# A change to a kernel

A Trainium2 kernel in raw Bass. Each change is traced through the code before it is run; then its result is given, and at the end why.

## The inputs

From the reference program:

~~~python
kernel_name = 'mk_vit_tower_d1_tok_img768_r4_cbe535'
~~~

The reference program's inputs, by name, type and shape:

~~~text
x: float32 [64, 3, 224, 224]
L0_tok_decode_weights: float32 [196, 192, 256]
L0_tok_decode_biases: float32 [196, 192]
L0_tok_merge_weights: float32 [196, 3]
L0_tok_merge_biases: float32 [196]
L0_attn_Wq: float32 [192, 768]
L0_attn_Wk: float32 [192, 768]
L0_attn_Wv: float32 [192, 384]
L0_attn_Wg: float32 [192, 384]
L0_attn_Wo: float32 [384, 192]
L0_attn_gn_weight: float32 [384]
L0_attn_gn_bias: float32 [384]
L0_ffn_switch_w: float32 [192, 8]
L0_ffn_switch_b: float32 [8]
L0_ffn_w1: float32 [8, 192, 768]
L0_ffn_b1: float32 [8, 768]
L0_ffn_w2: float32 [8, 768, 192]
L0_ffn_b2: float32 [8, 192]
~~~

## The kernel

This version passes the check below. Parts that the changes do not touch are left out, as marked.

~~~python
from contextlib import ExitStack
import numpy as np
import concourse.bass as bass
from concourse import mybir
ALU = mybir.AluOpType
ACT = mybir.ActivationFunctionType
AX = mybir.AxisListType
F32 = mybir.dt.float32
I32 = mybir.dt.int32
U32 = mybir.dt.uint32
BF16 = mybir.dt.bfloat16
B = 64
C = 3
N = 196
PD = 256
D = 192
H = 6
DQK = 128
DV = 64
E = 8
F = 768
HALF = N // 2
KC = PD // 128
DC = 96
ND = D // DC
NP = H // 2
NT = 2 * B
PAIRS = B // 2
TOKENS = B * N
CAP = int(1.25 * TOKENS / E)
EPS = 1e-5
RING = 7
# ... lines 33 to 38 stand in the diff
SLOTS = 4
NG += -NG % SLOTS
ROW = D + 4
EMPTY = 16384.0
PSTEPS = 28
ISTEPS = 14
TRIES = 2 * SLOTS - 1
PROUNDS = PSTEPS // TRIES
EARLY = PROUNDS + ISTEPS // TRIES
ROUNDS_OF_GROUPS = NG // SLOTS
FIXES = -(-EARLY * SLOTS // (ROUNDS_OF_GROUPS - EARLY))
assert FIXES <= SLOTS and FIXES * (ROUNDS_OF_GROUPS - EARLY) == EARLY * SLOTS
def constants():
    f = np.float32
    pos = np.arange(N, dtype=f)
    half = DQK // 2
    inv = (f(1.0) / f(10000.0) ** (np.arange(half, dtype=f) / f(half))).astype(f)
    angle = pos[:, None] * inv[None, :]
    zeta = (np.arange(half, dtype=f) + f(half)) / f(DQK)
    cos_t = np.zeros((128, 2, N), f)
    sin_t = np.zeros((128, 2, N), f)
    for k, sign in enumerate((1.0, -1.0)):
        decay = zeta[None, :] ** (f(sign) * pos[:, None] / f(512.0))
        c = (np.cos(angle) * decay).T.astype(f)
        s = (np.sin(angle) * decay).T.astype(f)
        cos_t[:, k] = np.concatenate([c, c])
        sin_t[:, k] = np.concatenate([-s, s])
    gam = np.array([1.0 - 2.0 ** (-(5 + h)) for h in range(H)], dtype=f)
    diff = pos[:, None] - pos[None, :]
    dm = gam[:, None, None] ** np.maximum(diff, 0)[None] * (diff >= 0).astype(f)[None]
    row = np.maximum(dm.sum(-1, keepdims=True), 1e-6)
    dm = (dm / np.sqrt(row) * DQK ** -0.5).astype(f)
    dmt = dm.transpose(2, 0, 1)
    mask = np.concatenate([dmt[:HALF], dmt[HALF:, :, HALF:]], axis=2)
    blk = np.zeros((128, 128), f)
    blk[:64, :64] = blk[64:, 64:] = 1.0 / 64
    steps = np.zeros((PSTEPS + ISTEPS,), f)
    steps[:PSTEPS] = 0.5 ** np.arange(1, PSTEPS + 1)
    steps[PSTEPS:] = 2.0 ** np.arange(ISTEPS - 1, -1, -1)
    tid = (np.arange(NT)[None, :] * HALF + np.arange(HALF)[:, None]).astype(f)
    NK = -(-TOKENS // G)
    fill = np.zeros((128, 2 * ROW), f)
    fill[:, ROW - 1] = fill[:, 2 * ROW - 1] = EMPTY
    regs = (np.arange(E) * REGION).astype(f)
    return {
        "c_cos": cos_t.reshape(128, -1), "c_sin": sin_t.reshape(128, -1),
        "c_mask": np.ascontiguousarray(mask).reshape(HALF, -1),
        "c_block": blk, "c_ident": np.eye(128, dtype=f),
        "c_before": np.triu(np.ones((HALF, HALF), f), 1),
        "c_steps": np.broadcast_to(steps, (HALF, PSTEPS + ISTEPS)).copy(),
        "c_tid": tid,
        "c_region": np.broadcast_to(regs, (HALF, E)).copy(),
        "c_expert": np.broadcast_to(np.tile(np.arange(E, dtype=f), 4), (HALF, 4 * E)).copy(),
        "c_fill": fill,
        "c_sizes": np.broadcast_to(np.arange(NK, dtype=f) * G, (E, NK)).reshape(1, -1).copy(),
        "c_upto": np.tril(np.ones((E, E), f)).reshape(1, -1),
        "c_group": np.arange(NG, dtype=f).reshape(1, -1),
# ... lines 96 to 108 left out
    def link(self, ins, alone=None):
# ... lines 110 to 114 left out
def later(r):
    return not isinstance(r, int) or r > 0
# ... lines 117 to 125 left out
def tokenize(nc, a, h_dram, bias_dram, xT):
    with ExitStack() as ctx:
        def sb(name, shape, dt=F32):
            return ctx.enter_context(nc.sbuf_tensor("tok_" + name, shape, dt))
        def sem(name):
            return ctx.enter_context(nc.semaphore(name))
# ... lines 132 to 145 left out
        ident = sb("ident", [128, 128])
# ... lines 147 to 151 left out
        banks = [ctx.enter_context(nc.psum_tensor(f"tok{i}", [128, 512], F32)) for i in range(8)]
# ... lines 153 to 157 left out
        h_out = [sem(f"tok_h_out{s}") for s in range(RING)]
# ... lines 159 to 165 left out
        block = ctx.enter_context(nc.Block())
        @block.sync
        def _(sp):
# ... lines 169 to 172 left out
            def load(j, s):
                sp.dma_start(patches[:, s], a["patches"][bass.ds(j, 1)].rearrange("o p x -> (o p) x")).then_inc(pair_in[s], 16)
            def load_bias(j, s):
                sp.dma_start(brow[:, s], bias_dram[bass.ds(j, 1)]).then_inc(brow_in[s], 16)
            def store(j, s):
                sp.dma_start(h_dram[bass.ds(j, 1)].rearrange("o u b f -> (o u b) f"), hs[:, s]).then_inc(h_out[s], 16)
            load(0, 0)
            sp.dma_start(ident[:], a["c_ident"]).then_inc(const_in, 16)
# ... lines 181 to 197 left out
            for s in range(RING):
                sp.wait_ge(h_out[s], 16 * ROUNDS)
# ... lines 200 to 204 left out
        def _(act):
            act.wait_ge(const_in, 32)
            act.wait_ge(setup, 2)
            def scale_first_channel(r, s):
                act.wait_ge(pair_in[s], r * 16 + 16)
                for u in range(2):
                    ins = act.activation(mix[:, s, u], pix[:, s, u, 0], ACT.Copy,
                                         scale=mwb[:, bass.ds(r * (RING * 2 * C) + (s * 2 + u) * C, 1)])
                ins.then_inc(scaled, 1)
            def copy_h(r, s):
                act.wait_ge(multiplied, r * RING + (s + 1))
                if later(r):
                    act.wait_ge(h_out[s], r * 16)
# ... lines 218 to 221 left out
            def copy_xt(r, s):
                act.wait_ge(turned, r * RING + (s + 1))
                for c in range(ND):
                    src = banks[TB[s]][0:DC, c * 128:(c + 1) * 128].rearrange("p (u b) -> p u b", u=2)
                    dst = xT.rearrange("p b c (u i) -> p c u b i", u=2)[:, c, :, :, bass.ds(r * RING + s, 1)]
                    ins = act.activation(dst.rearrange("p u b o -> p u (b o)"), src, ACT.Copy)
                ins.then_inc(xt_copied, 1)
            def step(r, s):
                scale_first_channel(r, s)
                if later(r) or s >= 1:
                    copy_h(*before(r, s, 1))
                if later(r) or s >= 2:
                    root(*before(r, s, 2))
                if later(r) or s >= 4:
# ... lines 236 to 248 left out
        def _(dve):
# ... lines 250 to 258 left out
            def merge_channels(r, s):
                dve.wait_ge(scaled, r * RING + (s + 1))
                for c in range(1, C):
                    for u in range(2):
                        ins = dve.scalar_tensor_tensor(
                            out=mix[:, s, u], in0=pix[:, s, u, c],
                            scalar=mwb[:, bass.ds(r * (RING * 2 * C) + (s * 2 + u) * C + c, 1)],
# ... lines 266 to 280 left out
            def step(r, s):
                merge_channels(r, s)
                if later(r) or s >= 1:
                    count(*before(r, s, 1))
                if later(r) or s >= 2:
# ... lines 286 to 297 left out
        def _(pe):
            pe.wait_ge(const_in, 32)
            pe.wait_ge(setup, 2)
            def product(r, s):
                pe.wait_ge(mixed, r * RING + (s + 1))
                if later(r) or s >= back(HB, s):
# ... lines 304 to 312 left out
            def turn(r, s):
                pe.wait_ge(normed, r * RING + (s + 1))
                if later(r) or s >= back(TB, s):
                    pe.wait_ge(xt_copied, r * RING + (s + 1 - back(TB, s)))
                for c in range(ND):
                    ins = pe.transpose(banks[TB[s]][0:DC, c * 128:(c + 1) * 128], xn[:, s, c * DC:(c + 1) * DC], ident[:])
                ins.then_inc(turned, 1)
            def step(r, s):
                product(r, s)
                if later(r) or s >= 3:
# ... lines 323 to 331 left out
class Plan:
    def __init__(self, ctx, nc, a):
        def sb(name, shape, dt=F32):
            return ctx.enter_context(nc.sbuf_tensor("plan_" + name, shape, dt))
# ... lines 336 to 353 left out
def plan_groups(dve, chain, plan, over, below, past, count, groups):
# ... lines 355 to 357 left out
    chain.link(dve.tensor_tensor(over, kept[:].unsqueeze(2).broadcast_to([1, E, NK]), plan.sizes[:], ALU.is_gt))
    chain.link(dve.tensor_reduce(ng[:], over, AX.X, ALU.add))
    chain.link(dve.tensor_tensor(below, plan.upto[:], ng[:].unsqueeze(1).broadcast_to([1, E, E]), ALU.mult))
    chain.link(dve.tensor_reduce(cum[:], below, AX.X, ALU.add))
    chain.link(dve.tensor_tensor(past, number[:].unsqueeze(2).broadcast_to([1, NG, E]),
                                 cum[:].unsqueeze(1).broadcast_to([1, NG, E]), ALU.is_ge))
    chain.link(dve.tensor_reduce(g_e[:], past, AX.X, ALU.add))
    chain.link(dve.tensor_tensor(past, past, ng[:].unsqueeze(1).broadcast_to([1, NG, E]), ALU.mult))
    chain.link(dve.tensor_reduce(first[:], past, AX.X, ALU.add))
    chain.link(dve.tensor_tensor(first[:], number[:], first[:], ALU.subtract))
    chain.link(dve.tensor_scalar(valid[:], g_e[:], float(E), float(G), ALU.is_lt, ALU.mult))
# ... lines 369 to 373 left out
def attend(nc, a, h_dram, z_dram, xT, prob, count, groups):
    with ExitStack() as ctx:
        def sb(name, shape, dt=F32):
            return ctx.enter_context(nc.sbuf_tensor("att_" + name, shape, dt))
        def sem(name):
            return ctx.enter_context(nc.semaphore(name))
        wq = sb("wq", [DC, ND, H * DQK])
        wk = sb("wk", [DC, ND, H * DQK])
        wv = sb("wv", [DC, ND, H * DV])
        wg = sb("wg", [DC, ND, H * DV])
# ... lines 384 to 386 left out
        sw = sb("sw", [DC, ND, E])
# ... lines 388 to 392 left out
        ident = sb("ident2", [128, 128])
# ... lines 394 to 396 left out
        plan = Plan(ctx, nc, a)
        expert = sb("expert", [HALF, 4, E])
        x = sb("x", [DC, 2, ND, N])
# ... lines 400 to 417 left out
        xf = sb("xf", [HALF, 4, D])
        xfT = sb("xfT", [DC, 2, ND, N])
# ... lines 420 to 428 left out
        qk_bank = [ctx.enter_context(nc.psum_tensor(f"qk{i}", [128, 512], F32)) for i in range(3)]
        s_bank = [ctx.enter_context(nc.psum_tensor(f"s{i}", [128, 512], F32)) for i in range(2)]
        o_bank = ctx.enter_context(nc.psum_tensor("o_bank", [128, 512], F32))
        ma = ctx.enter_context(nc.psum_tensor("ma", [128, 512], F32))
        mb = ctx.enter_context(nc.psum_tensor("mb", [128, 512], F32))
        v_weights_in, qk_weights_in, weights_in = sem("v_weights_in"), sem("qk_weights_in"), sem("weights_in")
# ... lines 435 to 446 left out
        xf_ready, xf_turned, xfT_copied = sem("xf_ready"), sem("xf_turned"), sem("xfT_copied")
# ... lines 448 to 452 left out
        block = ctx.enter_context(nc.Block())
        qk_loads = [(wq, "Wq"), (wk, "Wk"), (cos_t, "c_cos"), (sin_t, "c_sin")]
        loads = [(wg, "Wg"), (wo, "Wo"), (gnw, "gn_w"), (gnb, "gn_b"),
                 (sw, "sw"), (swb, "sb"), (mask, "c_mask"),
                 (block64, "c_block"), (ident, "c_ident"), (earlier, "c_before"), (tid, "c_tid"),
                 (expert, "c_expert"), (count, "c_region")]
        QK_IN, ALL_IN = 16 * len(qk_loads), 16 * len(loads)
        def two(t):
            return t.unsqueeze(1).broadcast_to([128, 2, N])
        def mark_empty(queue, experts_of_queue):
            queue.wait_ge(plan_in, 16 * len(plan.loads))
            queue.wait_ge(ends_ready, 1)
            for e in experts_of_queue:
                end = queue.value_load(plan.ends[0:1, e:e + 1], min_val=0, max_val=ZROWS - G)
                queue.dma_start(z_dram[bass.ds(end, G)].rearrange("(t p) f -> p t f", t=2), plan.fill[:]).then_inc(filled, 16)
        @block.sync
        def _(sp):
            def load_x(b, i):
                sp.dma_start(x[:, i], xT[:, bass.ds(b, 1)].rearrange("p o c n -> p (o c) n")).then_inc(x_in[i], 16)
            def load_residual(p):
                for i in range(2):
                    sp.dma_start(hres[:, i * 2:i * 2 + 2],
                                 h_dram[:, :, bass.ds(p * 2 + i, 1)].rearrange("q t i f -> q t (i f)")).then_inc(res_in, 16)
# ... lines 476 to 478 left out
            for k, (t, name) in enumerate(qk_loads + loads):
                dst = t[:] if len(t.shape) == 2 else t[:].rearrange("p x y -> p (x y)")
                src = a[name] if len(a[name].shape) == 2 else a[name].rearrange("p x y -> p (x y)")
                sp.dma_start(dst, src).then_inc(qk_weights_in if k < len(qk_loads) else weights_in, 16)
# ... lines 483 to 501 left out
        def _(pe):
            pe.wait_ge(v_weights_in, 16)
            def product(out, lhs, rhs):
                for c in range(ND):
                    ins = pe.matmul(out, lhs(c), rhs(c), start=(c == 0), stop=(c == ND - 1))
# ... lines 507 to 515 left out
            def gates(p, i, part):
                pe.wait_ge(v_copied, (p * 2 + i) * 2 + (part + 1))
                bank = (ma, mb)[part]
                for n, m in enumerate(((0, 1), (2,))[part]):
                    ins = product(bank[:, n * N:(n + 1) * N], lambda c: wg[:, c, m * 128:(m + 1) * 128],
                                  lambda c: x[:, i, c])
                ins.then_inc(g_made, 1)
            def project(p, i, n):
                b = p * 2 + i
                if later(b) or n >= 3:
# ... lines 526 to 532 left out
            def scores(p, i, hp):
                b = p * 2 + i
                pe.wait_ge(qk_rotated, b * 6 + (2 * hp + 2))
                for j in range(2):
                    h = 2 * hp + j
                    if later(b) or h >= 2:
# ... lines 539 to 543 left out
            def outputs(p, i, hp):
                b = p * 2 + i
                pe.wait_ge(s_decayed, b * 6 + (2 * hp + 2))
                if later(b) or hp >= 1:
                    pe.wait_ge(o_copied, b * 3 + hp)
                for j in range(2):
                    h = 2 * hp + j
                    at = slice(j * DV, (j + 1) * DV)
                    pe.matmul(o_bank[at, 0:N], v[:, i, 0, h * DV:(h + 1) * DV], sm[:, h, 0:N], start=True, stop=False)
                    ins = pe.matmul(o_bank[at, HALF:N], v[:, i, 1, h * DV:(h + 1) * DV], sm[:, h, N:N + HALF],
# ... lines 554 to 560 left out
            def project_out(tail, par, i, *free):
                bank = (ma, mb)[i]
                pe.wait_ge(gated_ready, tail + 1)
                pe.wait_ge(*free)
                for t in range(2):
                    for m in range(NP):
                        ins = pe.matmul(bank[0:HALF, t * D:(t + 1) * D], cc[:, par, i, m, t * HALF:(t + 1) * HALF],
                                        wo[:, m], start=(m == 0), stop=(m == NP - 1))
                ins.then_inc(wo_made, 1)
            def turn(tail, i, *free):
                bank = (mb, ma)[i]
                pe.wait_ge(xf_ready, tail * 2 + (i + 1))
                pe.wait_ge(*free)
                for c in range(ND):
                    for t in range(2):
                        ins = pe.transpose(bank[0:DC, c * N + t * HALF:c * N + (t + 1) * HALF],
                                           xf[:, i * 2 + t, c * DC:(c + 1) * DC], ident[0:HALF, 0:HALF])
                ins.then_inc(xf_turned, 1)
            def logits(tail):
                pe.wait_ge(xfT_copied, tail * 2 + 2)
                for t in range(4):
                    for c in range(ND):
                        ins = pe.matmul(ma[0:HALF, t * E:(t + 1) * E],
                                        xfT[:, t // 2, c, t % 2 * HALF:(t % 2 + 1) * HALF], sw[:, c],
                                        start=(c == 0), stop=(c == ND - 1))
                ins.then_inc(z_made, 1)
            def prefix(tail):
                pe.wait_ge(chosen_ready, tail + 1)
                pe.matmul(mb[0:HALF, 0:5 * E], earlier[:], chosen[:].rearrange("p t e -> p (t e)"), start=True, stop=False)
                for t in range(4):
                    ins = pe.matmul(mb[0:HALF, (t + 1) * E:5 * E], ones[:],
                                    chosen[:, t].unsqueeze(1).broadcast_to([HALF, 4 - t, E]), start=False, stop=(t == 3))
                ins.then_inc(prefix_made, 1)
            def finish(p, i, hp, what):
                if i == 1:
                    what(p, 0, hp)
                elif later(p):
                    what(p - 1, 1, hp)
            def first_image(p, par):
                b = p * 2
                tail, routing = later(p), later(p) and later(p - 1)
# ... lines 602 to 608 left out
                if not tail:
                    pe.wait_ge(weights_in, ALL_IN)
# ... lines 611 to 634 left out
            def second_image(p, par):
                b = p * 2 + 1
                tail, routing = later(p), later(p) and later(p - 1)
# ... lines 638 to 657 left out
            def pair(p, par):
                first_image(p, par)
                second_image(p, par)
            pair(0, 0)
            pair(1, 1)
            with pe.Fori(1, PAIRS // 2) as r:
                for par in range(2):
                    pair(r * 2 + par, par)
# ... lines 666 to 680 left out
        def _(act):
            def copy_outputs(p, par, i, hp):
                act.wait_ge(o_made, (p * 2 + i) * 3 + (hp + 1))
                if i == 0 and hp == 0 and later(p) and later(p - 1):
                    act.wait_ge(wo_made, (p - 1) * 2)
                act.activation(cc[:, par, i, hp], o_bank[:, 0:N], ACT.Copy).then_inc(o_copied, 1)
            def copy_xfT(tail, i):
                act.wait_ge(xf_turned, tail * 2 + (i + 1))
                act.activation(xfT[:, i].rearrange("p c n -> p (c n)"), (mb, ma)[i][0:DC, 0:ND * N],
                               ACT.Copy).then_inc(xfT_copied, 1)
# ... lines 691 to 693 left out
            def swap(b, n):
                act.wait_ge(qk_made, b * 6 + (n + 1))
                if later(b) or n >= 3:
# ... lines 697 to 705 left out
            def half_tanh(p, par, i, part):
                act.wait_ge(g_made, (p * 2 + i) * 2 + (part + 1))
                if later(p) and later(p - 1):
# ... lines 709 to 718 left out
            def finish(p, par, i, hp):
                if i == 1:
                    copy_outputs(p, par, 0, hp)
                elif later(p):
                    copy_outputs(p - 1, 1 - par, 1, hp)
            def image(p, par, i):
                b = p * 2 + i
                routing = i == 0 and later(p) and later(p - 1)
# ... lines 727 to 736 left out
                if i == 1 and later(p):
# ... lines 738 to 750 left out
            def pair(p, par):
                image(p, par, 0)
                image(p, par, 1)
            pair(0, 0)
            pair(1, 1)
            with act.Fori(1, PAIRS // 2) as r:
                for par in range(2):
                    pair(r * 2 + par, par)
# ... lines 759 to 769 left out
        def _(pool):
            def rotate(b, n):
# ... lines 772 to 775 left out
                if later(b):
                    pool.wait_ge(s_made, b * 6 - (4 - n // 2 * 2))
                pool.tensor_tensor(rot[:, n], straight[:, n % 3], swapped[:, n % 3], ALU.add).then_inc(qk_rotated, 1)
            def dispatch(tail):
                pool.wait_ge(slots_ready, tail + 1).then_inc(alone, 1)
                for t in range(4):
                    pool.indirect_dma_start(z_dram, bass.IndirectOffsetOnAxis(ap=slot_i[:, t:t + 1], axis=0),
                                            row[:, t], None).then_inc(rows_out, 16)
            def pair(p):
                for n in range(2 * NP):
                    rotate(p * 2, n)
                if later(p) and later(p - 1):
# ... lines 788 to 791 left out
            pair(0)
            pair(1)
            with pool.Fori(2, PAIRS) as p:
                pair(p)
# ... lines 796 to 799 left out
        def _(dve):
# ... lines 801 to 808 left out
            def scale_groupnorm(tail):
# ... lines 810 to 815 left out
                chain.link(dve.tensor_tensor(ga[:], gy[:], gnw[:].unsqueeze(1).broadcast_to(wide), ALU.mult))
                chain.link(dve.tensor_tensor(gb[:], gg[:, 0], ga[:], ALU.mult))
                dve.tensor_tensor(gb[:], gnb[:].unsqueeze(1).broadcast_to(wide), gb[:], ALU.subtract).then_inc(scale_ready, 1)
# ... lines 819 to 834 left out
            def straighten(p, i, n):
                b = p * 2 + i
                dve.wait_ge(qk_swapped, b * 6 + (n + 1))
                if later(b) or n >= 3:
# ... lines 839 to 841 left out
            def decay(p, i, hp):
                b = p * 2 + i
                for j in range(2):
                    h = 2 * hp + j
                    dve.wait_ge(s_made, b * 6 + (h + 1))
                    if later(b):
# ... lines 848 to 861 left out
            def add_residual(tail, i):
                if i == 0:
                    dve.wait_ge(res_in, tail * 32 + 32)
                    if later(tail):
                        dve.wait_ge(rows_out, tail * 64)
                dve.wait_ge(wo_made, tail * 2 + (i + 1))
                at = slice(i * 2, i * 2 + 2)
                dve.tensor_tensor(row[:, at, 0:D], (ma, mb)[i][0:HALF, 0:2 * D].rearrange("p (t f) -> p t f", t=2),
                                  hres[:, at], ALU.add).then_inc(res_added, 1)
# ... lines 871 to 878 left out
            def second_layernorm(tail):
# ... lines 880 to 883 left out
                for t in range(4):
                    ins = dve.tensor_scalar(xf[:, t], row[:, t, 0:D], lmv[:, t, 0:1], ly[:, t:t + 1],
# ... lines 886 to 888 left out
            def shift_logits(tail):
# ... lines 890 to 893 left out
                dve.tensor_tensor(z[:], z[:], zmax[:].unsqueeze(2).broadcast_to(wide), ALU.subtract).then_inc(z_shifted, 1)
            def route_tokens(tail):
# ... lines 896 to 900 left out
                dve.tensor_tensor(chosen[:, 0:4], expert[:], route[:].unsqueeze(2).broadcast_to(wide),
# ... lines 902 to 906 left out
                dve.tensor_tensor(prob.rearrange("p e t -> p t e")[:, bass.ds(tail * 4, 4), :], chosen[:, 0:4],
                                  row[:, :, D + 2:D + 3].broadcast_to(wide), ALU.mult)
                chain.link(dve.tensor_copy(row[:, :, D + 3], tid[:, bass.ds(tail * 4, 4)]))
            def place_tokens(tail):
                dve.wait_ge(prefix_made, tail + 1)
                free = count[:].unsqueeze(1).broadcast_to([HALF, 4, E])
# ... lines 913 to 918 left out
            def first_image(p, par):
                tail, routing = later(p), later(p) and later(p - 1)
# ... lines 921 to 924 left out
                else:
                    dve.wait_ge(weights_in, ALL_IN)
# ... lines 927 to 946 left out
            def second_image(p, par):
                tail = later(p)
# ... lines 949 to 966 left out
                    row_statistics(p - 1)
                    second_layernorm(p - 1)
            def pair(p, par):
                first_image(p, par)
                second_image(p, par)
            pair(0, 0)
            pair(1, 1)
            with dve.Fori(1, PAIRS // 2) as r:
                chain.enter(r - 1, PER_ROUND)
                for par in range(2):
                    pair(r * 2 + par, par)
            chain.leave(PAIRS // 2 - 1)
            decay(PAIRS - 1, 1, 2)
            shift_logits(PAIRS - 2)
            route_tokens(PAIRS - 2)
            output_statistics(PAIRS - 1, 1, 1)
            prepare_statistics()
            read_group_statistics(PAIRS - 1)
            scale_groupnorm(PAIRS - 1)
            place_tokens(PAIRS - 2)
            gate_outputs(PAIRS - 1, 1)
            for i in range(2):
                add_residual(PAIRS - 1, i)
            row_statistics(PAIRS - 1)
            second_layernorm(PAIRS - 1)
            shift_logits(PAIRS - 1)
            route_tokens(PAIRS - 1)
            place_tokens(PAIRS - 1)
            dve.memset(plan.ends[:, E:E + 1], E * REGION)
            dve.tensor_copy(plan.ends[:, 0:E], count[0:1]).then_inc(ends_ready, 1)
            dve.wait_ge(plan_in, 16 * len(plan.loads))
            scratch = [straight[0:1, i].rearrange("p j n -> p (j n)") for i in range(2)]
            scratch.append(swapped[0:1].rearrange("p i j n -> p (i j n)"))
            plan_groups(dve, chain, plan,
                        scratch[0][:, 0:E * plan.NK].rearrange("p (e k) -> p e k", e=E),
                        scratch[1][:, 0:E * E].rearrange("p (e k) -> p e k", e=E),
                        scratch[2][:, 0:NG * E].rearrange("p (g e) -> p g e", e=E), count, groups)
PER_ROUND = 96
def experts(nc, a, z_dram, limits_dram, prob, groups, out):
    with ExitStack() as ctx:
        def sb(name, shape, dt=F32):
            return ctx.enter_context(nc.sbuf_tensor("ffn_" + name, shape, dt))
        def sem(name):
# ... lines 1010 to 1023 stand in the diff
        y = sb("y", [128, S, T, D])
        token = sb("token", [128, S, T], U32)
        above = sb("above", [128, S, T])
        same = sb("same", [128, S, T])
        mine = sb("mine", [128, S, T])
        rest = sb("rest", [128, S, T])
        ident = sb("ident", [128, 128])
        fix_rows = sb("fix_rows", [128, FIXES, T, ROW])
        fix_lim = sb("fix_lim", [128, FIXES, 2])
        fix_kept = sb("fix_kept", [128, FIXES, T])
        fix_same = sb("fix_same", [128, FIXES, T])
        fix_xf = sb("fix_xf", [128, FIXES, T, D])
        fix_y = sb("fix_y", [128, FIXES, T, D])
        fix_token = sb("fix_token", [128, FIXES, T], U32)
        steps = sb("steps", [HALF, PSTEPS + ISTEPS])
        tid = sb("tid", [HALF, NT])
        ones = sb("ones", [HALF, HALF], BF16)
        hit = sb("hit", [HALF, E, NT], BF16)
        twos = sb("twos", [HALF, E, NT // 2], BF16)
        fours = sb("fours", [HALF, E, NT // 4], BF16)
        unlike = sb("unlike", [HALF, E, NT])
        late = sb("late", [HALF, E, NT])
        hits = sb("hits", [HALF, E])
        limit = sb("limit", [HALF, E, 2])
        trial = sb("trial", [HALF, E])
        good = sb("good", [HALF, E])
        short = sb("short", [HALF, E])
        SPAN = 16
        total = ctx.enter_context(nc.psum_tensor("total", [128, 512], F32))
        h_bank = [ctx.enter_context(nc.psum_tensor(f"ffn_h{i}", [128, 512], F32)) for i in range(3)]
        o_bank = [ctx.enter_context(nc.psum_tensor(f"ffn_o{i}", [128, 512], F32)) for i in range(2)]
        x_bank = [ctx.enter_context(nc.psum_tensor(f"ffn_x{i}", [128, 512], F32)) for i in range(2)]
        ident_in = sem("ident_in")
        rows_in = [sem(f"ffn_rows_in{s}") for s in range(S)]
        weights_in = [sem(f"ffn_weights_in{s}") for s in range(S)]
        xf_made, xf_turned, xfT_copied = sem("ffn_xf_made"), sem("ffn_xf_turned"), sem("ffn_xfT_copied")
        h_made, h_active, o_made = sem("ffn_h_made"), sem("ffn_h_active"), sem("ffn_o_made")
        o_read, y_made = sem("ffn_o_read"), sem("ffn_y_made")
        y_out = [sem(f"ffn_y_out{s}") for s in range(S)]
        chain_sem, alone = sem("ffn_chain"), sem("ffn_alone")
        block = ctx.enter_context(nc.Block())
        lim_in = [sem(f"lim_in{s}") for s in range(S)]
        fix_in = [sem(f"fix_in{j}") for j in range(FIXES)]
        fix_out = [sem(f"fix_out{j}") for j in range(FIXES)]
        fix_made, tables_in, ones_made = sem("fix_made"), sem("search_tables_in"), sem("search_ones")
# ... lines 1069 to 1074 stand in the diff
        def _(sp):
            def load(g, s):
# ... lines 1077 to 1083 stand in the diff
            def load_limit(g, s):
                e = sp.value_load(groups[0:1, bass.ds(g, 1), 0], min_val=0, max_val=E - 1)
                sp.dma_start(lim[:, s], limits_dram[bass.ds(e, 1)].broadcast_to([128, 2])).then_inc(lim_in[s], 16)
            def load_fix(f, j):
                e = sp.value_load(groups[0:1, bass.ds(f, 1), 0], min_val=0, max_val=E - 1)
                r = sp.value_load(groups[0:1, bass.ds(f, 1), 1], min_val=0, max_val=ZROWS - G)
                sp.dma_start(fix_rows[:, j], z_dram[bass.ds(r, G)].rearrange("(t p) f -> p t f", p=128)).then_inc(fix_in[j], 16)
                sp.dma_start(fix_lim[:, j], limits_dram[bass.ds(e, 1)].broadcast_to([128, 2])).then_inc(fix_in[j], 16)
            def free_slot(i, s):
                sp.wait_ge(y_made, i * S + (s + 1 - S))
            load(0, 0)
            sp.dma_start(ident[:], a["c_ident"]).then_inc(ident_in, 16)
            sp.dma_start(steps[:], a["c_steps"]).then_inc(tables_in, 16)
            sp.dma_start(tid[:], a["c_tid"]).then_inc(tables_in, 16)
            for s in range(1, S):
                load(s, s)
            with sp.Fori(1, EARLY) as i:
                for s in range(S):
                    free_slot(i, s)
                    load(i * S + s, s)
            for s in range(S - 1):
                free_slot(EARLY, s)
                load(EARLY * S + s, s)
            sp.wait_ge(limits_ready, EARLY - PROUNDS)
            sp.dma_start(limits_dram.rearrange("e x -> (e x)").unsqueeze(0),
                         limit[0:1].rearrange("p e x -> p (e x)")).then_inc(limits_out, 16)
            sp.wait_ge(limits_out, 16)
            for s in range(S):
                load_limit(EARLY * S + s, s)
            free_slot(EARLY, S - 1)
            load(EARLY * S + S - 1, S - 1)
            for j in range(FIXES):
                load_fix(j, j)
            with sp.Fori(EARLY + 1, ROUNDS_OF_GROUPS) as i:
                for s in range(S):
                    free_slot(i, s)
                    load(i * S + s, s)
                    load_limit(i * S + s, s)
                    if s < FIXES:
                        sp.wait_ge(fix_made, i * FIXES + (s + 1 - (EARLY + 1) * FIXES))
                        load_fix(i * FIXES + (s - EARLY * FIXES), s)
        @block.vector
        def _(dve):
            chain = Chain(dve, chain_sem)
            wide = [HALF, E, NT]
            def normalize(i, s):
                dve.wait_ge(rows_in[s], i * 16 + 16)
                for t in range(T):
                    ins = dve.tensor_scalar(xf[:, s, t], rows[:, s, t, 0:D], rows[:, s, t, D:D + 1],
                                            rows[:, s, t, D + 1:D + 2], ALU.subtract, ALU.mult)
                ins.then_inc(xf_made, 1)
            def number_tokens(i, s):
                if later(i):
                    dve.wait_ge(y_out[s], i * (T * 16))
                return dve.tensor_copy(token[:, s], rows[:, s, :, D + 3])
            def weigh(i, s):
# ... lines 1140 to 1147 left out
                chain.link(dve.tensor_tensor(rest[:, s], p, mine[:, s], ALU.subtract))
                for t in range(T):
                    ins = dve.scalar_tensor_tensor(out=base[:, s, t], in0=xf[:, s, t], scalar=rest[:, s, t:t + 1],
                                                   in1=rows[:, s, t, 0:D], op0=ALU.mult, op1=ALU.add)
                chain.link(ins)
            def combine(i, s, weight, rest):
                dve.wait_ge(o_made, group_of(i, s) + 1)
                src = o_bank[s % 2][:, 0:T * D].rearrange("p (t f) -> p t f", t=T)
                dve.tensor_tensor(made[:, s], src, b2[:, s].unsqueeze(1).broadcast_to([128, T, D]),
                                  ALU.add).then_inc(o_read, 1)
                dve.wait_ge(o_read, group_of(i, s) + 1)
                for t in range(T):
                    ins = dve.scalar_tensor_tensor(out=y[:, s, t], in0=made[:, s, t], scalar=weight(t),
                                                   in1=rest(t), op0=ALU.mult, op1=ALU.add)
# ... lines 1162 to 1171 left out
            def try_limit(k, phase):
                step = steps[:, bass.ds(k, 1)]
                chain.link(dve.tensor_scalar(trial[:], limit[:, :, phase], step, None, ALU.add))
                table, op = ((prob, ALU.is_ge), (late[:], ALU.is_lt))[phase]
                fold_hits(dve.tensor_tensor(hit[:], table, trial[:].unsqueeze(2).broadcast_to(wide), op))
# ... lines 1177 to 1180 left out
            def judge(k, phase):
# ... lines 1182 to 1186 left out
                chain.link(dve.scalar_tensor_tensor(out=limit[:, :, phase], in0=good[:], scalar=steps[:, bass.ds(k, 1)],
# ... lines 1188 to 1201 left out
            def settle_ties():
                fold_hits(dve.tensor_tensor(hit[:], prob, limit[:, :, 0:1].broadcast_to(wide), ALU.is_gt))
                sum_hits(PSTEPS)
                chain.link(dve.tensor_scalar(short[:], hits[:], -1.0, float(CAP), ALU.mult, ALU.add))
                chain.link(dve.tensor_tensor(unlike[:], prob, limit[:, :, 0:1].broadcast_to(wide), ALU.not_equal))
                chain.link(dve.scalar_tensor_tensor(out=late[:], in0=unlike[:], scalar=2 * EMPTY,
                                                    in1=tid[:].unsqueeze(1).broadcast_to(wide), op0=ALU.mult, op1=ALU.add))
            def fix(i, j):
                dve.wait_ge(fix_in[j], i * 32 - (EARLY - 1) * 32)
                p, number = fix_rows[:, j, :, D + 2], fix_rows[:, j, :, D + 3]
                if not isinstance(i, int) or i > EARLY:
                    dve.wait_ge(fix_out[j], i * (T * 16) - EARLY * T * 16)
                for t in range(T):
# ... lines 1215 to 1219 left out
                                                    in1=fix_same[:, j], op0=ALU.is_le, op1=ALU.mult))
                for t in range(T):
                    dve.scalar_tensor_tensor(out=fix_y[:, j, t], in0=fix_xf[:, j, t], scalar=fix_rows[:, j, t, D + 2:D + 3],
                                             in1=fix_rows[:, j, t, 0:D], op0=ALU.mult, op1=ALU.add)
                chain.link(dve.tensor_tensor(fix_kept[:, j], fix_kept[:, j], fix_same[:, j], ALU.add))
                chain.link(dve.scalar_tensor_tensor(out=fix_kept[:, j], in0=fix_kept[:, j], scalar=EMPTY, in1=number,
                                                    op0=ALU.mult, op1=ALU.add))
                dve.tensor_copy(fix_token[:, j], fix_kept[:, j]).then_inc(fix_made, 1)
            def late_group(i, s):
                number_tokens(i, s)
                normalize_next(i, s)
                weigh(i, s)
                if s < FIXES:
                    fix(i, s)
                combine(i, s, lambda t: mine[:, s, t:t + 1], lambda t: base[:, s, t])
            dve.memset(ones[:], 1.0).then_inc(ones_made, 1)
            chain.link(dve.memset(limit[:], 0.0))
            dve.wait_ge(tables_in, 32)
            normalize(0, 0)
            for s in range(S):
                early_group(0, s, 0)
            with dve.Fori(1, PROUNDS) as i:
                chain.enter(i - 1, 6 * TRIES)
                for s in range(S):
                    early_group(i, s, 0)
            chain.leave(PROUNDS - 1)
            settle_ties()
            with dve.Fori(PROUNDS, EARLY) as i:
                chain.enter(i - PROUNDS, 6 * TRIES)
                for s in range(S):
                    early_group(i, s, 1)
            chain.leave(EARLY - PROUNDS)
            for s in range(S):
                late_group(EARLY, s)
            with dve.Fori(EARLY + 1, LAST) as i:
                chain.enter(i - EARLY - 1, 6 * S + 4 * FIXES)
                for s in range(S):
                    late_group(i, s)
            chain.leave(LAST - EARLY - 1)
            for s in range(S):
                late_group(LAST, s)
        @block.tensor
        def _(pe):
            pe.wait_ge(ident_in, 16)
            def turn(i, s):
# ... lines 1265 to 1295 stand in the diff
                spans = NT // 4 // SPAN
                for k in range(spans):
                    ins = pe.matmul(total[0:HALF, 0:E * SPAN], ones[:], fours[:, :, k * SPAN:(k + 1) * SPAN],
                                    start=(k == 0), stop=(k == spans - 1))
                ins.then_inc(summed, 1)
            def turn_next(i, s):
                if s + 1 < S:
                    turn(i, s + 1)
                elif not (isinstance(i, int) and i == LAST):
                    turn(i + 1, 0)
            def early_group(i, s, phase):
                up(i, s)
                turn_next(i, s)
                count_hits(i * TRIES + (2 * s + phase))
                down(i, s)
                if s + 1 < S:
                    count_hits(i * TRIES + (2 * s + 1 + phase))
            def late_group(i, s):
                up(i, s)
                turn_next(i, s)
                down(i, s)
            turn(0, 0)
            pe.wait_ge(ones_made, 1)
            for s in range(S):
                early_group(0, s, 0)
            with pe.Fori(1, PROUNDS) as i:
                for s in range(S):
                    early_group(i, s, 0)
            count_hits(PSTEPS)
            with pe.Fori(PROUNDS, EARLY) as i:
                for s in range(S):
                    early_group(i, s, 1)
            with pe.Fori(EARLY, LAST) as i:
                for s in range(S):
                    late_group(i, s)
            for s in range(S):
                late_group(LAST, s)
        @block.scalar
# ... lines 1334 to 1345 stand in the diff
                gelu(i, s)
                if s + 1 < S:
                    copy_x(i, s + 1)
                elif not isinstance(i, int) or i + 1 < NG // S:
                    copy_x(i + 1, 0)
            copy_x(0, 0)
            for s in range(S):
                group(0, s)
            with act.Fori(1, NG // S - 1) as i:
                for s in range(S):
                    group(i, s)
            for s in range(S):
                group(NG // S - 1, s)
        @block.gpsimd
        def _(pool):
            def scatter(i, s):
                pool.wait_ge(y_made, group_of(i, s) + 1).then_inc(alone, 1)
                for t in range(T):
                    pool.indirect_dma_start(out, bass.IndirectOffsetOnAxis(ap=token[:, s, t:t + 1], axis=0),
                                            y[:, s, t], None, bounds_check=TOKENS - 1,
                                            oob_is_err=False).then_inc(y_out[s], 16)
            def scatter_fix(i, j):
                pool.wait_ge(fix_made, i * FIXES + (j + 1 - EARLY * FIXES)).then_inc(alone, 1)
                for t in range(T):
                    pool.indirect_dma_start(out, bass.IndirectOffsetOnAxis(ap=fix_token[:, j, t:t + 1], axis=0),
                                            fix_y[:, j, t], None, bounds_check=TOKENS - 1,
                                            oob_is_err=False).then_inc(fix_out[j], 16)
            with pool.Fori(0, EARLY) as i:
                for s in range(S):
                    scatter(i, s)
            for s in range(S):
                pool.wait_ge(y_out[s], 16 * T * EARLY)
            with pool.Fori(EARLY, ROUNDS_OF_GROUPS) as i:
                for s in range(S):
                    if s < FIXES:
                        scatter_fix(i, s)
                    scatter(i, s)
            for s in range(S):
                pool.wait_ge(y_out[s], 16 * T * ROUNDS_OF_GROUPS)
            for j in range(FIXES):
                pool.wait_ge(fix_out[j], 16 * T * (ROUNDS_OF_GROUPS - EARLY))
def laid_out(inputs):
    x = np.asarray(inputs["x"])
    c = np.ascontiguousarray
    x = x.reshape(B, C, 14, 16, 14, 16).transpose(2, 4, 3, 5, 1, 0).reshape(2, HALF, KC, 128, C, B)
    w = np.asarray(inputs["L0_tok_decode_weights"]).reshape(2, HALF, D, KC, 128)
    mw = np.asarray(inputs["L0_tok_merge_weights"]).reshape(2, HALF, C).transpose(1, 0, 2)
    out = {
        "patches": np.concatenate([x.transpose(1, 3, 0, 4, 2, 5).reshape(HALF, 128, -1),
                                   w.transpose(1, 4, 0, 3, 2).reshape(HALF, 128, -1)], axis=2),
        "mw_b": np.broadcast_to(mw.reshape(1, -1), (128, HALF * 2 * C)).copy(),
        "mw_rows": c(mw),
        "dec_bias": c(np.asarray(inputs["L0_tok_decode_biases"]).reshape(2, HALF, D).transpose(1, 0, 2)),
        "merge_bias": c(np.asarray(inputs["L0_tok_merge_biases"]).reshape(2, HALF).T),
    }
    for n in ("Wq", "Wk", "Wv", "Wg"):
        out[n] = c(np.asarray(inputs["L0_attn_" + n]).reshape(ND, DC, -1).transpose(1, 0, 2))
    out["Wo"] = c(np.asarray(inputs["L0_attn_Wo"]).reshape(NP, 128, D).transpose(1, 0, 2))
    out["gn_w"] = c(np.asarray(inputs["L0_attn_gn_weight"]).reshape(NP, 128).T)
# ... lines 1405 to 1411 stand in the diff
    out.update(constants())
    return out
def build(nc, a, out):
    h_dram = nc.dram_tensor("h_rows", (HALF, 2, B, D), F32, kind="Internal").ap()
    bias_dram = nc.dram_tensor("bias_rows", (HALF, 2, D), F32, kind="Internal").ap()
    z_dram = nc.dram_tensor("dispatched", (ZROWS, ROW), F32, kind="Internal").ap()
    limits_dram = nc.dram_tensor("limits", (E, 2), F32, kind="Internal").ap()
    with ExitStack() as ctx:
        prob = ctx.enter_context(nc.sbuf_tensor("prob", [HALF, E, NT], F32))
        count = ctx.enter_context(nc.sbuf_tensor("count", [HALF, E], F32))
        groups = ctx.enter_context(nc.sbuf_tensor("groups", [1, NG, 2], I32))
        with nc.sbuf_tensor("xT", [DC, B, ND, N], F32) as xT:
            tokenize(nc, a, h_dram, bias_dram, xT[:])
            attend(nc, a, h_dram, z_dram, xT[:], prob[:], count, groups)
        experts(nc, a, z_dram, limits_dram, prob[:], groups, out.rearrange("b n f -> (b n) f"))
def kernel(**inputs):
    import concourse.bacc as bacc
    from concourse.bass_utils import run_bass_kernel_spmd
    nc = bacc.Bacc("TRN2", target_bir_lowering=False, num_devices=1)
    arrays, a = {}, {}
    for name, value in laid_out(inputs).items():
        arrays["in_" + name] = value
        a[name] = nc.dram_tensor("in_" + name, value.shape, F32, kind="ExternalInput").ap()
    out = nc.dram_tensor("out", (B, N, D), F32, kind="ExternalOutput").ap()
    build(nc, a, out)
    r = run_bass_kernel_spmd(nc, [arrays], core_ids=[0])
    return r.results[0]["out"]
~~~

## The check

Each version is built for the chip and then run in the instruction-level simulator with its race detector on. The run must end, and the outputs must be finite and agree with the reference within bounds. A version can fail by a data race, a semaphore race, a deadlock, NaN or inf, wrong values, a read of memory that it has not written, or a refusal by the build. The simulator fills memory that was never written with NaN and refuses most reads of bytes that still belong to an earlier tile. The race detector takes semaphore waits and drains, with what follows from them, as order. Queue order serves between TensorE's matmuls and transposes, except in the row-tile case below; on another engine it does not order a compute instruction's write after an earlier compute instruction's read, whatever the distance. It also counts as data races, when nothing orders them, two engines on one PSUM bank and 32-partition quadrant, reads included; two matmuls from different row tiles of one tiling mode into one bank and quadrant; and two Pool instructions in which different Q7 cores both read or both write the same 16 partitions, the cores being counted from each operand's start partition. A wait on an engine's compute instruction covers its earlier compute instructions. Most reads of SBUF or PSUM bytes last written under another tensor's name are refused, padding included.

## Change 1, to the kernel above

~~~diff
--- before.py
+++ after.py
@@ -33,6 +33,10 @@
 ROUNDS = HALF // RING
 G = 256
 FM = F // 128
+HIGH = 128
+LOW = D - HIGH
+LOW_PAIRS = ((0, 2), (1, 4), (3, 5))
+UP_ORDER = tuple(m for pair in LOW_PAIRS for m in pair)
 REGION = TOKENS + G
 ZROWS = E * REGION + G
 NG = (TOKENS + E * (G - 1)) // G
@@ -1010,14 +1014,15 @@
             return ctx.enter_context(nc.semaphore(name))
         T = G // 128
         S = SLOTS
-        w1 = sb("w1", [DC, S, ND, F])
+        w1 = sb("w1", [128, S, F + F // 2])
         w2 = sb("w2", [128, S, FM, D])
         b1 = sb("b1", [128, S, FM])
         b2 = sb("b2", [128, S, D])
         lim = sb("lim", [128, S, 2])
         rows = sb("rows", [128, S, T, ROW])
         xf = sb("xf", [128, S, T, D])
-        xfT = sb("xfT", [DC, S, ND, G])
+        xf_low = xf[:, :, :, HIGH:].unsqueeze(3).broadcast_to([128, S, T, 2, LOW])
+        xfT = sb("xfT", [128, S, 2, G])
         hid = sb("hid", [128, S, FM, G])
         base = sb("base", [128, S, T, D])
         made = sb("made", [128, S, T, D])
@@ -1069,6 +1074,7 @@
         counted, summed, limits_ready, limits_out = sem("counted"), sem("summed"), sem("limits_ready"), sem("limits_out")
         WEIGHTS_IN = 4 * 16
         LAST = ROUNDS_OF_GROUPS - 1
+        UP_DONE = [max(UP_ORDER.index(m) for m in (2 * bank, 2 * bank + 1)) + 1 for bank in range(FM // 2)]
         def group_of(i, s):
             return i * S + s
         @block.sync
@@ -1077,7 +1083,7 @@
                 e = sp.value_load(groups[0:1, bass.ds(g, 1), 0], min_val=0, max_val=E - 1)
                 r = sp.value_load(groups[0:1, bass.ds(g, 1), 1], min_val=0, max_val=ZROWS - G)
                 sp.dma_start(rows[:, s], z_dram[bass.ds(r, G)].rearrange("(t p) f -> p t f", p=128)).then_inc(rows_in[s], 16)
-                sp.dma_start(w1[:, s], a["w1"][bass.ds(e, 1)].rearrange("o p c f -> (o p) c f")).then_inc(weights_in[s], 16)
+                sp.dma_start(w1[:, s], a["w1"][bass.ds(e, 1)].rearrange("o p f -> (o p) f")).then_inc(weights_in[s], 16)
                 sp.dma_start(w2[:, s], a["w2"][bass.ds(e, 1)].rearrange("o p m f -> (o p) m f")).then_inc(weights_in[s], 16)
                 sp.dma_start(b1[:, s], a["b1"][bass.ds(e, 1)].rearrange("o p m -> (o p) m")).then_inc(weights_in[s], 16)
                 sp.dma_start(b2[:, s], a["b2"][bass.ds(e, 1)].rearrange("o p f -> (o p) f")).then_inc(weights_in[s], 16)
@@ -1265,31 +1271,34 @@
                 pe.wait_ge(xf_made, group_of(i, s) + 1)
                 if later(i) or s >= 2:
                     pe.wait_ge(xfT_copied, group_of(i, s) - 1)
-                for c in range(ND):
-                    for t in range(T):
-                        ins = pe.transpose(x_bank[s % 2][0:DC, c * G + t * 128:c * G + (t + 1) * 128],
-                                           xf[:, s, t, c * DC:(c + 1) * DC], ident[:])
+                for t in range(T):
+                    pe.transpose(x_bank[s % 2][:, t * 128:(t + 1) * 128], xf[:, s, t, 0:HIGH], ident[:])
+                    ins = pe.transpose(x_bank[s % 2][:, G + t * 128:G + (t + 1) * 128], xf_low[:, s, t], ident[:])
                 ins.then_inc(xf_turned, 1)
             def up(i, s):
                 pe.wait_ge(weights_in[s], i * WEIGHTS_IN + WEIGHTS_IN)
                 pe.wait_ge(xfT_copied, group_of(i, s) + 1)
+                def out(m):
+                    return h_bank[m // 2][:, m % 2 * G:(m % 2 + 1) * G]
                 for m in range(FM):
                     if (later(i) or s) and m % 2 == 0:
-                        pe.wait_ge(h_active, i * (S * FM) + (s - 1) * FM + (m + 2))
-                    for c in range(ND):
-                        ins = pe.matmul(h_bank[m // 2][:, m % 2 * G:(m % 2 + 1) * G], w1[:, s, c, m * 128:(m + 1) * 128],
-                                        xfT[:, s, c], start=(c == 0), stop=(c == ND - 1))
-                    if m % 2:
-                        ins.then_inc(h_made, 1)
+                        pe.wait_ge(h_active, i * (S * FM) + (s - 1) * FM + UP_DONE[m // 2])
+                    pe.matmul(out(m), w1[:, s, m * 128:(m + 1) * 128], xfT[:, s, 0], start=(m % 2 == 0), stop=False,
+                              skip_group_check=True)
+                for n, pair in enumerate(LOW_PAIRS):
+                    for at, m in zip((slice(0, LOW), slice(LOW, 2 * LOW)), pair):
+                        ins = pe.matmul(out(m), w1[at, s, F + n * 128:F + (n + 1) * 128], xfT[at, s, 1],
+                                        start=False, stop=True, skip_group_check=True)
+                    ins.then_inc(h_made, 1)
             def down(i, s):
                 if later(i) or s >= 2:
                     pe.wait_ge(o_read, group_of(i, s) - 1)
                 for t in range(T):
-                    for m in range(FM):
+                    for n, m in enumerate(UP_ORDER):
                         if t == 0:
-                            pe.wait_ge(h_active, i * (S * FM) + (s * FM + m + 1))
+                            pe.wait_ge(h_active, i * (S * FM) + (s * FM + n + 1))
                         ins = pe.matmul(o_bank[s % 2][:, t * D:(t + 1) * D], hid[:, s, m, t * 128:(t + 1) * 128],
-                                        w2[:, s, m], start=(m == 0), stop=(m == FM - 1))
+                                        w2[:, s, m], start=(n == 0), stop=(n == FM - 1))
                 ins.then_inc(o_made, 1)
             def count_hits(n):
                 pe.wait_ge(counted, n + 1)
@@ -1334,12 +1343,12 @@
         def _(act):
             def copy_x(i, s):
                 act.wait_ge(xf_turned, group_of(i, s) + 1)
-                act.activation(xfT[:, s].rearrange("p c g -> p (c g)"), x_bank[s % 2][0:DC, 0:ND * G],
+                act.activation(xfT[:, s].rearrange("p c g -> p (c g)"), x_bank[s % 2][:, 0:2 * G],
                                ACT.Copy).then_inc(xfT_copied, 1)
             def gelu(i, s):
-                for m in range(FM):
-                    if m % 2 == 0:
-                        act.wait_ge(h_made, i * (S * FM // 2) + s * (FM // 2) + (m // 2 + 1))
+                for n, m in enumerate(UP_ORDER):
+                    if n % 2 == 0:
+                        act.wait_ge(h_made, i * (S * FM // 2) + s * (FM // 2) + (n // 2 + 1))
                     act.activation(hid[:, s, m], h_bank[m // 2][:, m % 2 * G:(m % 2 + 1) * G], ACT.Gelu,
                                    bias=b1[:, s, m:m + 1]).then_inc(h_active, 1)
             def group(i, s):
@@ -1405,7 +1414,10 @@
     out["gn_b"] = c(np.asarray(inputs["L0_attn_gn_bias"]).reshape(NP, 128).T)
     out["sw"] = c(np.asarray(inputs["L0_ffn_switch_w"]).reshape(ND, DC, E).transpose(1, 0, 2))
     out["sb"] = np.broadcast_to(np.tile(np.asarray(inputs["L0_ffn_switch_b"]), 4), (HALF, 4 * E)).copy()
-    out["w1"] = c(np.asarray(inputs["L0_ffn_w1"]).reshape(E, ND, DC, F).transpose(0, 2, 1, 3))
+    w1 = np.asarray(inputs["L0_ffn_w1"])
+    low = w1[:, HIGH:].reshape(E, LOW, FM, 128)
+    low = np.concatenate([low[:, :, [pair[k] for pair in LOW_PAIRS]].reshape(E, LOW, F // 2) for k in range(2)], axis=1)
+    out["w1"] = np.concatenate([w1[:, :HIGH], low], axis=2)
     out["w2"] = c(np.asarray(inputs["L0_ffn_w2"]).reshape(E, FM, 128, D).transpose(0, 2, 1, 3))
     out["b1"] = c(np.asarray(inputs["L0_ffn_b1"]).reshape(E, FM, 128).transpose(0, 2, 1))
     out["b2"] = np.broadcast_to(np.asarray(inputs["L0_ffn_b2"])[:, None, :], (E, 128, D)).copy()
~~~

### Trace

1. Hunks in order.
   - Constants: HIGH=128, LOW=64, LOW_PAIRS ((0,2),(1,4),(3,5)), UP_ORDER = 0,2,1,4,3,5.
   - Buffers: `w1` becomes [128, S, 1152], `xfT` [128, S, 2, G], and `xf_low` is a broadcast view of `xf`.
   - UP_DONE is a per-bank count for waits on `h_active`.
   - `load`: the `w1` DMA becomes a flat copy.
   - PE: `turn` writes `x_bank` on 128 partitions. `up` splits the contraction into 128+64 rows and moves the `h_made` increments. `down` walks UP_ORDER.
   - ACT: `copy_x` covers 128 partitions, and `gelu` walks UP_ORDER.
   - Host: `w1` is repacked.

2. Host packing against device layout. `w1[:, :HIGH]` is (8,128,768). `low` is (8,64,6,128); choosing blocks [0,1,3] and [2,4,5] gives two (8,64,384) arrays, stacked on axis 1 to (8,128,384). The concatenation is (8,128,1152), and F + F//2 = 1152. At column F + n*128, rows 0:64 hold block LOW_PAIRS[n][0] and rows 64:128 hold LOW_PAIRS[n][1]. That is what `w1[at, s, F + n * 128:F + (n + 1) * 128]` reads with `zip((slice(0, LOW), slice(LOW, 2 * LOW)), pair)`. Four DMAs still feed `weights_in[s]`, so 64 per trip is unchanged.

3. Space: `w1` falls from 4*2*768*4 = 24,576 to 4*1152*4 = 18,432 bytes per partition. `xfT` keeps 4*2*256*4 bytes. No growth there.

4. `turn`: does the duplicated low half reach both row halves? `xf_low[:, s, t]` is [128, 2, 64] with a step of 0 on the 2, so the transpose gives partitions 0..63 and 64..127 the same 64 features. Output columns are 0..255 for the high part and 256..511 for the low part, 512 fp32, exactly one bank. `copy_x` moves `x_bank[s % 2][:, 0:2 * G]` into `xfT`, every byte of which has been written. The count for `xf_turned` stays one per group, on the last transpose. Reuse of the bank is held by `pe.wait_ge(xfT_copied, group_of(i, s) - 1)`.

5. Accumulation bits. Each h bank gets `start=(m % 2 == 0)` from the even m. The odd m has start False, finds its columns clear after the bank-wide clearing, and overwrites; the low products then add. Order per bank: even high, odd high, then lows. The 64-row operands start at partitions 0 and 64 on both sides, legal row tiles. Sums come out as high plus low, so arithmetic is sound.

6. Does `UP_DONE` free the right banks for the next group? Positions in UP_ORDER: 0→0, 2→1, 1→2, 4→3, 3→4, 5→5. Bank 0 (m=0,1): max(0,2)+1 = 3. Bank 1 (m=2,3): max(1,4)+1 = 5. Bank 2 (m=4,5): 6. For group 1 the PE waits on `h_active` >= 3, 5 and 6 before the even matmuls, and `gelu` increments in this order. Between groups, the banks are protected. `down` for group 0 waits for n+1 = 1..6 in the same order and reads `hid` for that m, so this matches as well.

7. Within one group, what does `gelu` read after each `h_made`? The old code incremented after odd m, when both halves of a bank were finished. The new code increments after each low pair:
   - pair 0 writes m=0 (bank 0) and m=2 (bank 1), then `h_made` = 1;
   - pair 1 writes m=1 (bank 0) and m=4 (bank 2), then 2;
   - pair 2 writes m=3 (bank 1) and m=5 (bank 2), then 3.

   For group 0, `gelu` at n=0 waits for `h_made` >= 0 + 0 + 1 and then runs the activation from `h_bank[0][:, 0:256]`, which is m=0.

8. What keeps the PE out of bank 0 meanwhile? After the second matmul of pair 0, the PE goes straight on to `pe.matmul(out(1), ...)`, which writes `h_bank[0][:, 256:512]`, partitions 0..127. Inside the LOW_PAIRS loop there is no `wait_ge` at all. The only `h_active` waits stand in the earlier high loop and concern the previous group. The ACT read of bank 0 therefore waits only for pair 0, and pair 1's write to bank 0 waits for nothing from ACT. The columns are disjoint, but the Trainium skill's PSUM page says that TensorE writing and ScalarE reading one bank and quadrant collide even at disjoint columns. The check counts this pairing as a data race. The opening stays open.

9. The same holds for the second activation. n=1 reads m=2 from `h_bank[1][:, 0:256]` after `h_made` 1, while pair 2 writes m=3 to `h_bank[1][:, 256:512]`. After `h_made` 2, n=3 reads m=4 from bank 2, while pair 2 writes m=5 to bank 2. A middle trip (i=5, s=2) shifts the thresholds to 60+6+1 = 67 and so on, with the same pattern; the last round repeats it.

10. Two matmuls from different row tiles in one bank? m=0 and m=1 use rows 0..63 in bank 0; m=4 and m=5 use rows 64..127 in bank 2. m=2 uses rows 64..127 and m=3 rows 0..63, both in bank 1. Two others stand between them, but no wait does. The skill's TensorE page says matmuls start and complete in order; its PSUM page says different row tiles into one bank need software ordering. Under the check's rule queue order does not serve here, so this is a second exposed pair. Within each pair the banks differ (0/1, 0/2, 1/2), so a pair alone is safe.

11. Do the waits still finish? `h_made` gets three increments per group, matching S*FM//2 = 12 per round; `h_active` six, matching 24. No wait lacks its increment, so no hang is visible.

12. Weighing: layout, bits and counts hold. The faults are in bank ownership within a group. In the very first expert group, bank 0 is read by ACT at n=0 while the PE's m=1 product is unordered against it; the row-tile pair m=2/m=3 in bank 1 follows in the same loop. Both are missing orders, present on every trip, so the race detector should report a PSUM bank conflict before wrong values or a stall can appear. The forecast is a data race.

Verdict before the run: it fails with a data race (chance of passing: 4 in 100).

### Result

The version was refused by the build.

~~~text
AssertionError: matmul: the stationary operand (lhsT) lowers to [[1536, 128], [0, 2], [1, 64]], which must be a [K, M] pattern with exactly one free dimension (got 3 dims including the partition dim); slice or rearrange lhsT so its free dims merge (the compiler back end: "RHS AP can only have one free dimension")
  line 1438, in build: experts(nc, a, z_dram, limits_dram, prob[:], groups, out.rearrange("b n f -> (b n) f"))
  line 1267, in experts: @block.tensor
  line 1326, in _: turn(0, 0)
  line 1276, in turn: ins = pe.transpose(x_bank[s % 2][:, G + t * 128:G + (t + 1) * 128], xf_low[:, s, t], ident[:])
~~~

## Trying a fix

The message refuses the stationary operand of the second transpose in `turn`: `xf_low[:, s, t]` lowers to `[[1536, 128], [0, 2], [1, 64]]`. Here 1536 is S*T*D = 4*2*192, the row of `xf`; the step 0 of the added `broadcast_to` cannot merge with the 64 features, so two free dimensions remain. Step 4 judged values only. Two plain [128, 64] transposes, into partitions 0 to 63 and 64 to 127, supply the same copy. The refusal hid the openings of steps 8 to 10: `gelu` starts after `h_made` 1 while low products still write its banks, and m=3 follows m=2 in bank 1 from another row tile. A repair must hold ACT for all three increments; here the PE is also made to wait before the last pair.

~~~diff
--- before.py
+++ after.py
@@ -1022,5 +1022,4 @@
         rows = sb("rows", [128, S, T, ROW])
         xf = sb("xf", [128, S, T, D])
-        xf_low = xf[:, :, :, HIGH:].unsqueeze(3).broadcast_to([128, S, T, 2, LOW])
         xfT = sb("xfT", [128, S, 2, G])
         hid = sb("hid", [128, S, FM, G])
@@ -1274,5 +1273,6 @@
                 for t in range(T):
                     pe.transpose(x_bank[s % 2][:, t * 128:(t + 1) * 128], xf[:, s, t, 0:HIGH], ident[:])
-                    ins = pe.transpose(x_bank[s % 2][:, G + t * 128:G + (t + 1) * 128], xf_low[:, s, t], ident[:])
+                    for at in (slice(0, LOW), slice(LOW, 2 * LOW)):
+                        ins = pe.transpose(x_bank[s % 2][at, G + t * 128:G + (t + 1) * 128], xf[:, s, t, HIGH:D], ident[:])
                 ins.then_inc(xf_turned, 1)
             def up(i, s):
@@ -1287,4 +1287,6 @@
                               skip_group_check=True)
                 for n, pair in enumerate(LOW_PAIRS):
+                    if n == 2:
+                        pe.wait_ge(h_made, i * (S * FM // 2) + s * (FM // 2) + n)
                     for at, m in zip((slice(0, LOW), slice(LOW, 2 * LOW)), pair):
                         ins = pe.matmul(out(m), w1[at, s, F + n * 128:F + (n + 1) * 128], xfT[at, s, 1],
@@ -1348,6 +1350,6 @@
             def gelu(i, s):
                 for n, m in enumerate(UP_ORDER):
-                    if n % 2 == 0:
-                        act.wait_ge(h_made, i * (S * FM // 2) + s * (FM // 2) + (n // 2 + 1))
+                    if n == 0:
+                        act.wait_ge(h_made, i * (S * FM // 2) + s * (FM // 2) + FM // 2)
                     act.activation(hid[:, s, m], h_bank[m // 2][:, m % 2 * G:(m % 2 + 1) * G], ACT.Gelu,
                                    bias=b1[:, s, m:m + 1]).then_inc(h_active, 1)
~~~

Each low transpose now has one free dimension, and both halves of `x_bank` are still written before `copy_x`. The PE waits for two increments of its own group, already queued, and ACT for all three, so totals stay and no cycle arises. The `UP_DONE` waits still guard the next group. The remaining risk is the row-tile products, which the build never reached, and their order after the 128-row products in the same bank. A pass is likelier than not. Chance of passing: 77 in 100.

The patched version was refused by the build.

~~~text
DOES NOT COMPILE: (Matmult: I-7274)Source Kernel "kernel:"File "kernel.py",line 1276 [INTERNAL_ERROR] [NCC_IBIR151] PSUM partition on transpose matrix multiplication outputs must be 0, got partition 64 instead!
[cut]
~~~

### A second try, on top of the first

The first try removed the two-dimensional operand, so the first fault is gone; its replacement broke another rule. Line 1276 is the patched low transpose, and NCC_IBIR151 says that a transpose output must start at partition 0, got 64: that is `slice(LOW, 2 * LOW)`, the second value of `at`. The trace below the message is cut. The change needs the low 64 features on partitions 64 to 127 as well, for `xfT[at, s, 1]`. The kernel already has an ordinary matmul that writes from partition 64: `outputs` in `attend`, with `o_bank[at, 0:N]`. A matmul with `xf[:, s, t, HIGH:D]` stationary and `ident` moving gives the same [64, 128] block, each output being one value times 1.0 plus zeros. A repair here needs no buffer, copy or wait.

~~~diff
--- before.py
+++ after.py
@@ -1274,5 +1274,6 @@
                     pe.transpose(x_bank[s % 2][:, t * 128:(t + 1) * 128], xf[:, s, t, 0:HIGH], ident[:])
                     for at in (slice(0, LOW), slice(LOW, 2 * LOW)):
-                        ins = pe.transpose(x_bank[s % 2][at, G + t * 128:G + (t + 1) * 128], xf[:, s, t, HIGH:D], ident[:])
+                        ins = pe.matmul(x_bank[s % 2][at, G + t * 128:G + (t + 1) * 128], xf[:, s, t, HIGH:D], ident[:],
+                                        start=True, stop=True)
                 ins.then_inc(xf_turned, 1)
             def up(i, s):
~~~

Each low matmul contracts over all 128 partitions, so no second row tile enters `x_bank`. Start True makes it overwrite, and the bits it clears harm no open sum, since every output there is a single product. The last instruction still raises `xf_turned`. A non-finite row would now spread over its block, but the empty rows come from `c_fill`, which is finite. The row-tile products in `up` are the main risk. Chance of passing: 78 in 100.

The patched version passed the check.

The run confirms that the build accepts the plain operand, the matmul into partitions 64 to 127 and the row-tile products; the patched version was not run on a chip. The fault is cured, at the price of a second low instruction per `t`. "A repair must hold ACT for all three increments" is too strong: n=0 reads bank 0, complete after two. That overlap is given up. Neither added wait was tested alone.

## Why change 1 failed

The Trainium skill's TensorE page gives a transpose as `out = in.T @ identity`, which makes the data the stationary operand. The deciding rule comes from the first message: that operand must be a [K, M] pattern with exactly one free dimension. The two free dims of `xf_low[:, s, t]` would merge only if the outer step equalled 64; the broadcast makes it 0. Before the change `turn` passed a plain slice of `xf`, one run of DC features, and wrote its output from partition 0.

The first try kept that plain form and met a second rule, which its message states: a transpose's output starts at PSUM partition 0. Before the change `0:DC` met it. An ordinary matmul is not held to it, as `outputs` in `attend` shows, so the identity matmul can fill the upper 64 partitions. No operand with two free dims remains in `turn`, and `xfT` still holds the low features on both row halves.

On a chip. The build refuses this version, so no program exists and nothing reaches a chip.

The trace in hindsight. Step 4 went wrong. It quoted `xf_low[:, s, t]`, wrote down "[128, 2, 64] with a step of 0 on the 2", and asked of that view only which features reach which rows. The step also checked the bank's size, the `xf_turned` count and the bank's reuse, and these checks hold, so "Step 4 judged values only" above is too narrow. That TensorE would take such a view as stationary was assumed. Setting its steps, 0 and 1, beside the plain slice `xf[:, s, t, c * DC:(c + 1) * DC]` that it replaced would have shown an operand that cannot merge to one free dim. The broadcast in `prefix` is no precedent, as it stands in the moving operand. Step 12's "The faults are in bank ownership within a group" leaves this operand out, and its forecast of a data race fails with it: the build refuses the version before the race detector can run.

The bank conflict of steps 7 to 9 and the row-tile pair of step 10 follow from the printed lines, but no run reached them: the first try brought in waits against both before the build went through. The patched version passed the race detector with these waits in place. That fits the reading without proving that the detector would have reported either.

To carry over. When a change feeds a broadcast or rearranged view to a transpose or as lhsT, write out its [step, count] list and check that the free dims merge into one; check too that a transpose's output starts at partition 0. A broadcast accepted as the moving operand does not show that the stationary side takes it.
